# A change to a kernel

A Trainium2 kernel in raw Bass. Each change is traced through the code before it is run; then its result is given, and at the end why.

## The inputs

The reference program's inputs, by name, type and shape:

~~~text
x: float32 [16, 128, 256]
ctx_1024: float32 [16, 128, 256]
g_xattn: float32 [1]
g_ffn: float32 [1]
L0_xattn_wq: float32 [256, 256]
L0_xattn_bq: float32 [256]
L0_xattn_wk: float32 [256, 256]
L0_xattn_bk: float32 [256]
L0_xattn_wv: float32 [256, 256]
L0_xattn_bv: float32 [256]
L0_xattn_wo: float32 [256, 256]
L0_xattn_bo: float32 [256]
L0_ffn_ln_gamma: float32 [256]
L0_ffn_ln_beta: float32 [256]
L0_ffn_Wr: float32 [8, 256]
L0_ffn_W12: float32 [8, 2048, 256]
L0_ffn_W3: float32 [8, 256, 1024]
~~~

## The kernel

This version passes the check below. Parts that the changes do not touch are left out, as marked.

~~~python
from contextlib import ExitStack
import concourse.bass as bass
from concourse import mybir
F32 = mybir.dt.float32
F32R = mybir.dt.float32r
BF16 = mybir.dt.bfloat16
F16 = mybir.dt.float16
I32 = mybir.dt.int32
U32 = mybir.dt.uint32
ALU = mybir.AluOpType
ACT = mybir.ActivationFunctionType
AX_X = mybir.AxisListType.X
P = 128
SEQS, T, D = 16, 128, 256
H, HD = 16, 16
DC = D // P
SB = 2
XCUT = (0, 2, 6, 11, 16)
NSB = SEQS // SB
GH = 4
GPS = H // GH
NG = SB * GPS
E, K, FF = 8, 2, 1024
TOKENS = SEQS * T
CAP = -(-(-(-TOKENS * K * 5 // 4)) // E)
CT = CAP // P
ROW = D + E + 1
CHUNKS = ((0, 384), (384, 256))
FT = FF // P
CT0 = CHUNKS[0][1] // P
UNIT = 2048
NU = 3
VW = 3 * HD + 2
NEG = -3.0e38
PSCALE = 16384.0
EPS = 1e-5
CLAMP = 10000.0
CONSTS = 11 + 3 * E - 1
HR = P // HD
KM = 16 * HR // 2
LATE = 1.0e6
def gated_block(nc, x, ctxT, gates, biases, wqT, wkT, wvT, woT, bo, gamma, beta, wrT, w12T, w3T, out):
    with ExitStack() as top:
        def sem(name):
            return top.enter_context(nc.semaphore(name))
        def sb(stack, name, shape, dt):
            return stack.enter_context(nc.sbuf_tensor(name, shape, dt))
        buf = nc.dram_tensor("expert_rows", (E * CAP, ROW), F32).ap()
# ... lines 49 to 54 left out
        pa = ExitStack()
# ... lines 56 to 91 left out
        before = sb(pa, "before", [P, P], BF16)
# ... lines 93 to 100 left out
        mhalf = sb(pa, "mhalf", [P, SEQS], F32)
        xr = [sb(pa, f"xr{i}", [P, SB, ROW], F32) for i in range(2)]
        xnT = sb(pa, "xnT", [P, DC, SB * T], F32)
        st2 = sb(pa, "st2", [P, SB, 6], F32)
        mv2 = sb(pa, "mv2", [P, SB, 2], F32)
        lnv = sb(pa, "lnv", [P, SB], F32)
        lnr = sb(pa, "lnr", [P, SB], F32)
        lgc = sb(pa, "lgc", [P, SB, E], F32)
        lgs = sb(pa, "lgs", [P, SB, E], F32)
        lex = sb(pa, "lex", [P, SB, E], F32)
        lsm = sb(pa, "lsm", [P, SB], F32)
        lse = sb(pa, "lse", [P, SB], F32)
        lrc = sb(pa, "lrc", [P, SB], F32)
        top8 = sb(pa, "top8", [P, SB, 8], F32)
        topi = sb(pa, "topi", [P, SB, 8], U32)
        pick = sb(pa, "pick", [P, K, SB, E], F32)
        member = sb(pa, "member", [P, SEQS, E], BF16)
        late = sb(pa, "late", [P, SB, E], F32)
        slot = sb(pa, "slot", [P, SB, E], F32)
        pslot = sb(pa, "pslot", [P, K, SB, E], F32)
        two_e = sb(pa, "two_e", [P, E], F32)
        many = sb(pa, "many", [P, E], F32)
        many_e = sb(pa, "many_e", [P, E], F32)
        flagf = sb(pa, "flagf", [P, 1], F32)
        lower = sb(pa, "lower", [P, E, E], F32)
        many_l = sb(pa, "many_l", [P, E, E], F32)
        pastf = sb(pa, "pastf", [P, E], F32)
        slotu = [sb(pa, f"slotu{i}", [P, K * SB], U32) for i in range(2)]
        pa.close()
        pc = top
        wh0 = sb(pc, "wh0", [P, NU, UNIT], F32R)
        wl0 = sb(pc, "wl0", [P, NU, UNIT], F32R)
        wh1 = sb(pc, "wh1", [P, NU, UNIT], F32R)
        wl1 = sb(pc, "wl1", [P, NU, UNIT], F32R)
        bXh = [sb(pc, f"bXh{i}", [P, DC, CAP], F32R) for i in range(2)]
        bXl = [sb(pc, f"bXl{i}", [P, DC, CAP], F32R) for i in range(2)]
        hH = [sb(pc, f"hH{c}", [P, FT, w], F32R) for c, (_, w) in enumerate(CHUNKS)]
        hL = [sb(pc, f"hL{c}", [P, FT, w], F32R) for c, (_, w) in enumerate(CHUNKS)]
        sil = [sb(pc, f"sil{i}", [P, 384], F32) for i in range(2)]
        hF = [sb(pc, f"hF{i}", [P, 384], F32) for i in range(2)]
        ysc = [sb(pc, f"ysc{i}", [P, CT, D], F32) for i in range(2)]
        Wh, Wl = [wh0, wh1], [wl0, wl1]
        bank = [top.enter_context(nc.psum_tensor(f"bank{i}", [P, 512], F32)) for i in range(8)]
        S, Tb, O = bank[0:2], bank[2:4], bank[4:6]
        Xo, Xp = bank[6], bank[7]
        K0, Q0 = bank[4:6]
        orec = [O[i][:, 8 * VW:8 * VW + 8] for i in range(2)]
        Gb, Ub, Yb, Xc = bank[0:2], bank[2:4], bank[4:6], bank[6:8]
        ld_x = [sem(f"ld_x{i}") for i in range(len(XCUT) - 1)]
        ld_ctx = [sem(f"ld_ctx{i}") for i in range(2)]
        ld_wq, ld_wk, ld_wv, ld_wo, ld_wr = (sem(n) for n in ("ld_wq", "ld_wk", "ld_wv", "ld_wo", "ld_wr"))
        ld_b, ld_g, ld_c = sem("ld_b"), sem("ld_g"), sem("ld_c")
        ld_pad, st_x2 = sem("ld_pad"), sem("st_x2")
        ld_st = [sem(f"ld_st{i}") for i in range(2)]
        ld_rows = [sem(f"ld_rows{i}") for i in range(2)]
        ld_rows_rest = sem("ld_rows_rest")
        const_mem, pool_chain = sem("const_mem"), sem("pool_chain")
        pad_ok, ident_ok, const_ok, bias_ok = sem("pad_ok"), sem("ident_ok"), sem("const_ok"), sem("bias_ok")
        gates_ok, pool_ln1, pool_xbo = sem("gates_ok"), sem("pool_ln1"), sem("pool_xbo")
        dve_st, dve_mv1, dve_xn1 = sem("dve_st"), sem("dve_mv1"), sem("dve_xn1")
        pool_xc, pool_xn1 = sem("pool_xc"), sem("pool_xn1")
        pe_xT, act_xT, pe_q, act_qh, pe_k, act_kh = (sem(n) for n in ("pe_xT", "act_xT", "pe_q", "act_qh", "pe_k", "act_kh"))
        dve_kl, dve_ql = sem("dve_kl"), sem("dve_ql")
        km_zero, ld_km = [sem("km_zero0"), sem("km_zero1")], [sem("ld_km0"), sem("ld_km1")]
        pe_v, pe_bo, dve_bo, act_vf, act_v1, pool_vr, act_v2, pool_v3 = (sem(n) for n in ("pe_v", "pe_bo", "dve_bo", "act_vf", "act_v1", "pool_vr", "act_v2", "pool_v3"))
        pe_s, dve_max, act_exp = (sem(n) for n in ("pe_s", "dve_max", "act_exp"))
        pe_t, act_hi, dve_lo, pe_pv, dve_os, dve_rec, dve_on = (sem(n) for n in ("pe_t", "act_hi", "dve_lo", "pe_pv", "dve_os", "dve_rec", "dve_on"))
# ... lines 168 to 171 left out
        pool_sent = sem("pool_sent")
        dve_lgs, dve_mem, dve_wp, pe_rk, dve_rk, dve_idx = (sem(n) for n in ("dve_lgs", "dve_mem", "dve_wp", "pe_rk", "dve_rk", "dve_idx"))
        scattered = [sem(f"scattered{i}") for i in range(2)]
        pe_cnt, dve_cnt, flag_ok = sem("pe_cnt"), sem("dve_cnt"), sem("flag_ok")
# ... lines 176 to 183 left out
        R_CHAIN = 3
        C_CHAIN = 3
        R_SLOT = 3
        PIECES = 12
        QW = UNIT // 4
        def more_rows(flags, e):
            return ((flags >> e) & 1) > 0
        def turn_of(m, one):
            return (m, 0, SB) if one is None else (m + one, one, one + 1)
        def x_tile(i):
            return x_all[:, bass.ds(i * D, D)]
        block = top.enter_context(nc.Block())
        @block.sync
        def _(sp):
            def load_x(s):
                a, b = XCUT[s], XCUT[s + 1]
                sp.dma_start(xv[:, a:b, :], xrows[:, a:b, :]).then_inc(ld_x[s], 16)
            def load_w(dst, src, done):
                sp.dma_start(dst[:, :, :], src.rearrange("(c p) o -> p c o", p=P)).then_inc(done, 16)
            def load_ctx(n, par):
                sp.dma_start(cT[par][:, :, :], ctxT[:, bass.ds(n * SB * T, SB * T)].rearrange("(c p) t -> p c t", p=P))\
                  .then_inc(ld_ctx[par], 16)
            def load_stage(u, src):
                sp.dma_start(stage[u % 2][:, :], src).then_inc(ld_st[u % 2], 16)
# ... lines 208 to 214 left out
            def spread_keys(n, par, parts):
                sp.wait_ge(dve_kl, n + 1)
                for a in parts:
                    r = slice(a * HD, (a + 1) * HD)
                    sp.dma_start(kM[par][r, :, a:H:HR, :].bitcast(F32), k2[r, :, :, :].bitcast(F32)).then_inc(ld_km[a // GH], 16)
            def pad(experts):
                for e in experts:
                    sp.dma_start(buf[e * CAP:(e + 1) * CAP, :].rearrange("(j p) w -> p j w", p=P),
                                 padrow[:, :, :]).then_inc(ld_pad, 16)
# ... lines 224 to 237 left out
            def store_x2(n):
                sp.wait_ge(dve_x2, SB * n + SB)
                sp.dma_start(out[0:TOKENS, :].rearrange("(i p) d -> p i d", p=P)[:, bass.ds(n * SB, SB), :],
                             x_all[:, bass.ds(n * SB * D, SB * D)].rearrange("p (i d) -> p i d", d=D)).then_inc(st_x2, 16)
            def turn(n, par):
                sp.wait_ge(pe_v, n - 1)
                load_ctx(n, par)
                if isinstance(n, int) and n == 2:
                    pad(range(E // 2, E))
                    sp.dma_start(out[TOKENS:TOKENS + CAP, :].rearrange("(j p) d -> p j d", p=P),
                                 zrow[:, :].unsqueeze(1).to_broadcast([P, CT, D])).then_inc(ld_pad, 16)
                spread_keys(n, par, range(HR))
                store_x2(n - 2)
# ... lines 251 to 259 left out
            def w3_piece(e):
                return w3T[e].rearrange("(f p) d -> p f d", p=P)
            def load_rows(e, par):
                sp.dma_start(rows[par][:, :, :], buf[bass.ds(e * CAP, CAP), :].rearrange("(c p) w -> p c w", p=P))\
                  .then_inc(ld_rows[par], 16)
# ... lines 265 to 286 left out
            def fetch(e, par):
                if isinstance(e, int) and e < 2:
                    load_rows(e, par)
                    load_weights(e, par, (0, 1, 2))
                else:
                    load_weights(e, par, (0, 1))
                    sp.wait_ge(expert_added, e - 1)
                    load_rows(e, par)
                    load_weights(e, par, (2,))
# ... lines 296 to 300 left out
        def _(pool):
            chained = [0]
            def then(ins):
                chained[0] += 1
                ins.then_inc(pool_chain, 1)
                pool.wait_ge(pool_chain, chained[0])
# ... lines 307 to 320 left out
            def rstd1(a, b):
                pool.wait_ge(dve_mv1, b)
                then(pool.tensor_scalar(ve_all[:, a:b], mv_all[:, a:b, 1], EPS, None, ALU.add))
                pool.tensor_tensor(rs_all[:, a:b], ve_all[:, a:b], mhalf[:, a:b], ALU.pow).then_inc(pool_ln1, 1)
# ... lines 325 to 331 left out
            pool.wait_ge(ld_b, 16)
            pool.tensor_scalar(bq4[:, :], bqkv[:, 0, :], HD ** -0.5, None, ALU.mult).then_inc(bias_ok, 1)
            pool.memset(onesb[:, :], 1.0).then_inc(const_ok, 1)
            for v3 in V3:
                pool.memset(v3[:, :, :, 3 * HD:3 * HD + 1], 1.0).then_inc(const_ok, 1)
                pool.memset(v3[:, :, :, 3 * HD + 1:VW], 0.0).then_inc(const_ok, 1)
            for e in range(E):
                pool.memset(two_e[:, e:e + 1], float(2 ** e)).then_inc(const_ok, 1)
# ... lines 340 to 349 left out
            def values_rest(n, par):
                pool.wait_ge(act_v1, n + 1)
                pool.tensor_tensor(vr[:, :, :].rearrange(vh, d=HD), vf[:, :, :].rearrange(vh, d=HD), V3[par][:, :, :, 0:HD], ALU.subtract)\
                    .then_inc(pool_vr, 1)
            def values_third(n, par):
                pool.wait_ge(act_v2, n + 1)
                pool.tensor_tensor(V3[par][:, :, :, 2 * HD:3 * HD], vr[:, :, :].rearrange(vh, d=HD), V3[par][:, :, :, HD:2 * HD], ALU.subtract)\
                    .then_inc(pool_v3, 1)
            def residual(n, par, prev1):
                if prev1:
                    pool.wait_ge(dve_x2, SB * n - SB)
                pool.tensor_tensor(xbo[par][:, :, :], x_all[:, bass.ds(n * SB * D, SB * D)].rearrange("p (i d) -> p i d", d=D),
                                   tbo[:, :].unsqueeze(1).to_broadcast([P, SB, D]), ALU.add).then_inc(pool_xbo, 1)
            def normalize_inputs(n):
                pool.wait_ge(pe_xT, n)
                seqs = bass.ds(n * SB, SB)
                pool.tensor_tensor(xn1[:, :, :], x_all[:, bass.ds(n * SB * D, SB * D)].rearrange("p (i d) -> p i d", d=D),
                                   mv_all[:, seqs, 0].unsqueeze(2).to_broadcast([P, SB, D]), ALU.subtract).then_inc(pool_xc, 1)
                pool.wait_ge(pool_xc, n - 1)
                pool.tensor_tensor(xn1[:, :, :], xn1[:, :, :], rs_all[:, seqs].unsqueeze(2).to_broadcast([P, SB, D]), ALU.mult)\
                    .then_inc(pool_xn1, 1)
            def norm2(m, j):
                i = SB * m + j
                pool.wait_ge(dve_mv2, i + 1).then_inc(pool_passed, 1)
                pool.tensor_scalar(lnv[:, j:j + 1], mv2[:, j, 1:2], 1.0 + EPS, EPS * EPS, ALU.mult, ALU.add).then_inc(pool_rs2, 1)
                pool.wait_ge(pool_rs2, 2 * i + 1)
                pool.tensor_tensor(lnr[:, j:j + 1], lnv[:, j:j + 1], mhalf[:, 0:1], ALU.pow).then_inc(pool_rs2, 1)
            def normalize2(m, mpar, j, reuse):
# ... lines 378 to 380 left out
                r = xr[mpar][:, j, 0:D]
                pool.tensor_tensor(r, x_tile(i), mv2[:, j, 0:1].to_broadcast([P, D]), ALU.subtract).then_inc(pool_xg, 1)
                pool.wait_ge(pool_rs2, 2 * i + 2)
                pool.wait_ge(pool_xg, 3 * i + 1)
                pool.tensor_tensor(r, r, lnr[:, j:j + 1].to_broadcast([P, D]), ALU.mult).then_inc(pool_xg, 1)
                pool.wait_ge(pool_xg, 3 * i + 2)
                pool.tensor_tensor(r, r, gab[:, :], ALU.mult).then_inc(pool_xg, 1)
                pool.wait_ge(pool_xg, 3 * i + 3)
                pool.tensor_tensor(r, r, beb[:, :], ALU.add).then_inc(pool_xr, 1)
            def token_numbers(m, mpar):
                pool.tensor_copy(xr[mpar][:, :, D + E:ROW].bitcast(I32), tokid[:, bass.ds(m * SB, SB)].unsqueeze(2)).then_inc(pool_tok, 1)
            def rows_known(m, one=None):
                s, j0, j1 = turn_of(m, one)
                pool.wait_ge(pool_tok, m + 1).then_inc(pool_passed, 1)
                pool.wait_ge(dve_wp, s + 1).then_inc(pool_passed, 1)
                pool.wait_ge(dve_idx, s + 1).then_inc(pool_passed, 1)
            def scatter(mpar, r, j):
                c = r * SB + j
                pool.indirect_dma_start(out=buf, out_offset=bass.IndirectOffsetOnAxis(slotu[mpar][:, c:c + 1], 0),
                                        in_=xr[mpar][:, j, :], in_offset=None, bounds_check=E * CAP - 1,
                                        oob_is_err=False).then_inc(scattered[mpar], 16)
            def body(n, par, prev1, prev2, cur, nxt, nxt2, reuse):
                if prev1:
                    residual(n, par, prev1)
                    norm2(n - 1, 0)
                    normalize2(n - 1, 1 - par, 0, reuse)
                if nxt2:
                    normalize_inputs(n + 2)
                if prev1:
                    norm2(n - 1, 1)
                    normalize2(n - 1, 1 - par, 1, reuse)
                if nxt:
                    values_rest(n + 1, 1 - par)
                if prev2:
                    token_numbers(n - 2, par)
                    rows_known(n - 2)
                    for j in range(SB):
                        scatter(par, 0, j)
                if nxt:
                    values_third(n + 1, 1 - par)
                if prev2:
                    for j in range(SB):
                        scatter(par, 1, j)
# ... lines 424 to 464 left out
            def add_tile(e, par, c, done):
                pool.wait_ge(dve_ysc, CT * e + c + 1).then_inc(pool_passed, 1)
                pool.indirect_dma_start(out=out, out_offset=bass.IndirectOffsetOnAxis(rows[par][:, c, D + E:ROW].bitcast(U32), 0),
                                        in_=ysc[par][:, c, :], in_offset=None, bounds_check=TOKENS + CAP - 1,
                                        oob_is_err=True, compute_op=ALU.add).then_inc(done, 16)
            def add_rows(e, par):
                for c in range(CT0):
# ... lines 472 to 487 left out
        def _(act):
            act.dma_start(gate[:, :], gates.partition_broadcast(P)).then_inc(ld_g, 16)
            act.dma_start(bqkv[:, :, :], biases).then_inc(ld_b, 16)
            def exps_of_logits(m, one=None):
                s, j0, j1 = turn_of(m, one)
                act.wait_ge(dve_lgs, s + 1)
                act.activation(lex[:, j0:j1, :], lgs[:, j0:j1, :], ACT.Exp).then_inc(act_ex, 1)
            def x2_columns(m, bank, one=None):
                s, j0, j1 = turn_of(m, one)
                act.wait_ge(pe_x2T, s + 1)
                act.activation(xnT[:, :, j0 * T:j1 * T], bank[:, 0:DC * (j1 - j0) * T].rearrange("p (c t) -> p c t", c=DC), ACT.Copy)\
                   .then_inc(act_x2T, 1)
            def input_columns(n):
                act.wait_ge(pe_xT, n + 1)
                act.activation(xT[:, :, :], Xp[:, :].rearrange("p (c t) -> p c t", c=DC), ACT.Copy, scale=HD ** -0.5).then_inc(act_xT, 1)
            def queries(n, par, bank):
                act.wait_ge(pe_q, n + 1)
                for t in range(DC):
                    act.activation(q2[par][:, 0, t, :], bank[:, t * SB * T:(t + 1) * SB * T], ACT.Identity, bias=bq4[:, t:t + 1])\
                       .then_inc(act_qh, 1)
            def keys(n, bank):
                act.wait_ge(pe_k, n + 1)
                if n > 0:
                    for half in ld_km:
                        act.wait_ge(half, KM * n)
                for t in range(DC):
                    act.activation(k2[:, 0, t, :], bank[:, t * SB * T:(t + 1) * SB * T], ACT.Identity, bias=bqkv[:, 1, t:t + 1])\
                       .then_inc(act_kh, 1)
            def values(n, bank):
                act.wait_ge(pe_v, n + 1)
                if n > 0:
                    act.wait_ge(pool_v3, n)
                act.activation(vf[:, :, :], bank[:, :].rearrange("p (b d) -> p b d", d=D), ACT.Copy).then_inc(act_vf, 1)
            def values1(n, par):
                act.wait_ge(act_vf, n + 1)
                act.activation(V3[par][:, :, :, 0:HD], vf[:, :, :].rearrange("p b (h d) -> p b h d", d=HD), ACT.Copy).then_inc(act_v1, 1)
            def values2(n, par):
                act.wait_ge(pool_vr, n + 1)
                act.activation(V3[par][:, :, :, HD:2 * HD], vr[:, :, :].rearrange("p b (h d) -> p b h d", d=HD), ACT.Copy).then_inc(act_v2, 1)
            def output_columns(i, bank):
                act.wait_ge(pe_oT, i + 1)
                act.activation(oT[:, :, :], bank[:, 0:D].rearrange("p (c t) -> p c t", c=DC), ACT.Copy).then_inc(act_oT, 1)
            def exps(G, g, early):
                act.wait_ge(dve_max, G + 1)
                if not early:
                    act.wait_ge(pe_t, G - 1)
                for h in range(GH):
                    ins = act.activation(p32[g % 2][:, h, :], S[g % 2][:, h * T:(h + 1) * T], ACT.Exp, bias=nm[g % 2][:, h:h + 1])
                ins.then_inc(act_exp, 1)
            def high_probs(G, g, early):
                act.wait_ge(pe_t, G + 1)
                if not early:
                    act.wait_ge(pe_pv, G - 1)
                act.activation(pT[g % 2][:, 0, :, :], Tb[g % 2][:, :].rearrange("p (h t) -> p h t", h=GH), ACT.Copy, scale=PSCALE).then_inc(act_hi, 1)
            def body(n, par, prev1, prev2, cur, nxt):
                for g in range(NG):
                    G = NG * n + g
                    if g == 7 and nxt:
                        values(n + 1, Xp)
                        values1(n + 1, 1 - par)
                    if (cur and g >= 2) or (prev1 and g < 2):
                        high_probs(G - 2, g % 2, not prev1 and g < 4)
                    if g == 0 and prev1:
                        output_columns(SB * (n - 1), Xo)
                    elif g == 2 and prev2:
                        x2_columns(n - 2, Xo)
                    elif g == 3 and nxt:
                        keys(n + 1, Xp)
                    if cur:
                        exps(G, g, not prev1 and g < 2)
                    if g == 0 and cur:
                        values2(n, par)
                    if g == 0 and nxt:
                        input_columns(n + 1)
                    elif g == 4 and prev2:
                        exps_of_logits(n - 2)
                    if g == 4 and prev1:
                        output_columns(SB * (n - 1) + 1, Xo)
                    if g == 4 and nxt:
                        queries(n + 1, 1 - par, Xp)
            def zero_low_keys(quarter):
                act.activation(kM[1][:, 1, quarter * GH:(quarter + 1) * GH, :].rearrange("p h (a t) -> p (h a) t", t=P),
                               ident32[:, :].unsqueeze(1).to_broadcast([P, 2 * GH, P]), ACT.Copy, scale=0.0).then_inc(km_zero[1], 1)
            act.wait_ge(ld_g, 16)
            act.activation(tg[:, :], gate[:, :], ACT.Tanh).then_inc(gates_ok, 1)
            act.wait_ge(ld_b, 16)
            act.wait_ge(ident_ok, 1)
            act.activation(kM[0][:, 1, :, :].rearrange("p h (a t) -> p (h a) t", t=P),
                           ident32[:, :].unsqueeze(1).to_broadcast([P, 2 * H, P]), ACT.Copy, scale=0.0).then_inc(km_zero[0], 1)
            zero_low_keys(0)
            keys(0, K0)
# ... lines 579 to 608 left out
            def stage_uses(i, par, k):
                s = (par + k) % 2
                return 3 * i + sum(1 for pp_, kk in ((0, 0), (0, 1), (0, 2), (1, 0), (1, 1), (1, 2))
                                   if (pp_ + kk) % 2 == s and (pp_, kk) <= (par, k))
            def high(i, par, q12):
                k, q = q12 // 4, q12 % 4
                s = (par + k) % 2
                if q == 0:
                    act.wait_ge(ld_st[s], 16 * stage_uses(i, par, k))
                act.activation(Wh[par][:, k, q * QW:(q + 1) * QW], stage[s][:, q * QW:(q + 1) * QW], ACT.Copy)\
                    .then_inc(act_wh, 1)
            def rows_high(e, par, a):
                c, d = a // 2, a % 2
                o, w = CHUNKS[c]
                act.wait_ge(pe_bT, 4 * e + a + 1)
                act.activation(bXh[par][:, d, o:o + w], Xc[a % 2][:, 0:w], ACT.Copy).then_inc(act_bh, 1)
            def hidden_high(e, j):
                c, f = j // FT, j % FT
                w = CHUNKS[c][1]
                act.wait_ge(dve_h, 16 * e + j + 1)
                act.activation(hH[c][:, f, :], hF[j % 2][:, 0:w], ACT.Copy).then_inc(act_hh, 1)
# ... lines 630 to 684 left out
        def _(dve):
            def stats1(a, b):
                for i in range(a, b):
                    if i in XCUT:
                        dve.wait_ge(ld_x[XCUT.index(i)], 16)
                    dve.bn_stats(st_all[:, i, :], xv[:, i, :]).then_inc(dve_st, 1)
                for i in range(a, b):
                    dve.wait_ge(dve_st, i + 1)
                    dve.bn_aggr(mv_all[:, i, :], st_all[:, i, :]).then_inc(dve_mv1, 1)
            def normalize_inputs(n):
                if not (isinstance(n, int) and n == 0):
                    dve.wait_ge(pe_xT, n)
                for j in range(SB):
                    i = SB * n + j
                    dve.tensor_scalar(xn1[:, j, :], x_tile(i), mv_all[:, bass.ds(i, 1), 0], rs_all[:, bass.ds(i, 1)],
                                      ALU.subtract, ALU.mult).then_inc(dve_xn1, 1)
            def stats2(m, j):
                i = SB * m + j
                dve.wait_ge(dve_x2, i + 1)
                dve.bn_stats(st2[:, j, :], x_tile(i)).then_inc(dve_st2, 1)
                dve.wait_ge(dve_st2, i + 1).then_inc(dve_passed, 1)
                if i >= SB:
                    dve.wait_ge(pool_xg, 3 * (i - SB) + 1)
                dve.bn_aggr(mv2[:, j, :], st2[:, j, :]).then_inc(dve_mv2, 1)
            def normalize2(j):
                m, mpar = NSB - 1, (NSB - 1) % 2
                i = SB * m + j
                dve.wait_ge(pool_rs2, 2 * i + 2)
                dve.wait_ge(scattered[mpar], 16 * K * SB * (m // 2))
                r = xr[mpar][:, j, 0:D]
                dve.scalar_tensor_tensor(r, x_tile(i), mv2[:, j, 0:1], gab[:, :], ALU.subtract, ALU.mult).then_inc(dve_xg, 1)
                dve.wait_ge(dve_xg, j + 1)
                dve.scalar_tensor_tensor(r, r, lnr[:, j:j + 1], beb[:, :], ALU.mult, ALU.add).then_inc(dve_xr, 1)
            def clip_logits(m, bank, one=None):
                s, a, b = turn_of(m, one)
                dve.wait_ge(pe_lg, s + 1)
                dve.tensor_scalar(lgc[:, a:b, :], bank[:, 0:(b - a) * E].rearrange("p (j e) -> p j e", e=E), -CLAMP, CLAMP, ALU.max, ALU.min)\
                   .then_inc(dve_lg, 1)
            def sort_logits(m, one=None):
                s, a, b = turn_of(m, one)
                dve.wait_ge(dve_lg, s + 1).then_inc(dve_passed, 1)
                for j in range(a, b):
                    ins = dve.max(top8[:, j, :], lgc[:, j, :])
                ins.then_inc(dve_c, 1)
            def shift_logits(m, one=None):
                s, a, b = turn_of(m, one)
                dve.wait_ge(dve_c, C_CHAIN * s + 1)
                dve.tensor_tensor(lgs[:, a:b, :], lgc[:, a:b, :], top8[:, a:b, 0:1].to_broadcast([P, b - a, E]), ALU.subtract)\
                   .then_inc(dve_lgs, 1)
            def sum_exps(m, one=None):
                s, a, b = turn_of(m, one)
                dve.wait_ge(act_ex, s + 1)
                dve.tensor_reduce(lsm[:, a:b], lex[:, a:b, :], AX_X, ALU.add).then_inc(dve_r, 1)
            def guard_sum(m, one=None):
                s, a, b = turn_of(m, one)
                dve.wait_ge(dve_r, R_CHAIN * s + 1)
                dve.tensor_scalar(lse[:, a:b], lsm[:, a:b], 1e-12, None, ALU.add).then_inc(dve_r, 1)
            def invert_sum(m, one=None):
                s, a, b = turn_of(m, one)
                dve.wait_ge(dve_r, R_CHAIN * s + 2)
                dve.reciprocal(lrc[:, a:b], lse[:, a:b]).then_inc(dve_r, 1)
            def sort_experts(m, one=None):
                s, a, b = turn_of(m, one)
                dve.wait_ge(dve_c, C_CHAIN * s + 1).then_inc(dve_passed, 1)
                for j in range(a, b):
                    ins = dve.max_index(topi[:, j, :], top8[:, j, :], lgc[:, j, :])
                ins.then_inc(dve_c, 1)
            def pick_experts(m, one=None):
                s, a, b = turn_of(m, one)
                dve.wait_ge(dve_c, C_CHAIN * s + 2)
                dve.tensor_tensor(pick[:, :, a:b, :], iota8[:, :].unsqueeze(1).unsqueeze(1).to_broadcast([P, K, b - a, E]),
                                  topi[:, a:b, 0:K].rearrange("p j r -> p r j").unsqueeze(3).to_broadcast([P, K, b - a, E]), ALU.is_equal)\
                   .then_inc(dve_c, 1)
            def members(m, one=None):
                s, a, b = turn_of(m, one)
                dve.wait_ge(dve_c, C_CHAIN * s + 3)
                dve.tensor_tensor(member[:, SB * m + a:SB * m + b, :], pick[:, 0, a:b, :], pick[:, 1, a:b, :], ALU.add).then_inc(dve_mem, 1)
            def gate_columns(m, mpar, one=None):
                s, a, b = turn_of(m, one)
                dve.wait_ge(dve_r, R_CHAIN * s + 3)
                dve.scalar_tensor_tensor(xr[mpar][:, a:b, D:D + E], lex[:, a:b, :], tg[:, 1:2],
                                         lrc[:, a:b].unsqueeze(2).to_broadcast([P, b - a, E]), ALU.mult, ALU.mult).then_inc(dve_wp, 1)
            def shifted_logits(m, bank, one=None):
                clip_logits(m, bank, one)
                sort_logits(m, one)
                shift_logits(m, one)
            def all_probs(m, mpar, one=None):
                sum_exps(m, one)
                guard_sum(m, one)
                invert_sum(m, one)
                gate_columns(m, mpar, one)
            def choose_experts(m, one=None):
                sort_experts(m, one)
                pick_experts(m, one)
                members(m, one)
            def slots(m, mpar, bank, one=None, probs_between=False):
                s, a, b = turn_of(m, one)
                dve.wait_ge(pe_rk, s + 1)
                rk = bank[:, 0:(b - a) * E].rearrange("p (j e) -> p j e", e=E)
                dve.tensor_tensor(late[:, a:b, :], rk, limit[:, :].unsqueeze(1).to_broadcast([P, b - a, E]), ALU.is_ge).then_inc(dve_rk, 1)
                if probs_between:
                    invert_sum(m, one)
                dve.wait_ge(dve_rk, R_SLOT * s + 1)
                dve.scalar_tensor_tensor(slot[:, a:b, :], late[:, a:b, :], LATE, rk, ALU.mult, ALU.add).then_inc(dve_rk, 1)
                dve.wait_ge(dve_rk, R_SLOT * s + 2)
                dve.tensor_tensor(pslot[:, :, a:b, :], pick[:, :, a:b, :], slot[:, a:b, :].unsqueeze(1).to_broadcast([P, K, b - a, E]), ALU.mult)\
                   .then_inc(dve_rk, 1)
                if probs_between:
                    gate_columns(m, mpar, one)
                dve.wait_ge(dve_rk, R_SLOT * s + 3)
                with nc.allow_low_precision(reason="whole numbers, one of the eight summands is not zero"):
                    dve.tensor_reduce(slotu[mpar][:, :].rearrange("p (r j) -> p r j", j=SB)[:, :, a:b], pslot[:, :, a:b, :], AX_X, ALU.add)\
                       .then_inc(dve_idx, 1)
            def largest(G, g):
                dve.wait_ge(pe_s, G + 1)
                dve.tensor_reduce(nm[g % 2][:, :], S[g % 2][:, :].rearrange("p (h t) -> p h t", t=T), AX_X, ALU.max, negate=True)\
                   .then_inc(dve_max, 1)
            def low_probs(G, g):
                dve.wait_ge(act_hi, G + 1)
                dve.scalar_tensor_tensor(pT[g % 2][:, 1, :, :], Tb[g % 2][:, :].rearrange("p (h t) -> p h t", h=GH), PSCALE,
                                         pT[g % 2][:, 0, :, :], ALU.mult, ALU.subtract).then_inc(dve_lo, 1)
            def heads_out(kk, k, early):
                ob = O[k % 2][:, 0:8 * VW].rearrange("p (h w) -> p h w", w=VW)
                dve.wait_ge(pe_pv, 2 * kk + 2)
                if not early:
                    dve.wait_ge(dve_on, kk)
                dve.tensor_reduce(osum[:, :, :], ob[:, :, 0:3 * HD].rearrange("p h (c d) -> p h d c", d=HD), AX_X, ALU.add)\
                   .then_inc(dve_os, 1)
                dve.reciprocal(orec[k % 2], ob[:, :, 3 * HD]).then_inc(dve_rec, 1)
                dve.wait_ge(dve_os, kk + 1)
                dve.wait_ge(dve_rec, kk + 1)
                return ob
            def heads_scale(kk, k, seq_before):
                if k % 2 == 0 and seq_before is not None:
                    dve.wait_ge(pe_oT, seq_before + 1)
                dve.tensor_tensor(oN[:, (k % 2) * P:(k % 2 + 1) * P].rearrange("p (h d) -> p h d", d=HD), osum[:, :, :],
                                  orec[k % 2].unsqueeze(2).to_broadcast([P, 8, HD]), ALU.mult).then_inc(dve_on, 1)
            def gated(n, par, b, bank):
                i = SB * n + b
                dve.wait_ge(pe_y, i + 1)
                dve.wait_ge(pool_xbo, n + 1)
                dve.scalar_tensor_tensor(x_tile(i), bank[:, 0:D], tg[:, 0:1], xbo[par][:, b, :], ALU.mult, ALU.add).then_inc(dve_x2, 1)
            def keys_low(n, bank):
                dve.wait_ge(act_kh, DC * (n + 1))
                for t in range(DC):
                    ins = dve.scalar_tensor_tensor(k2[:, 1, t, :], bank[:, t * SB * T:(t + 1) * SB * T], bqkv[:, 1, t:t + 1],
                                                   k2[:, 0, t, :].bitcast(F32), ALU.add, ALU.subtract)
                ins.then_inc(dve_kl, 1)
            def queries_low(n, par, bank):
                dve.wait_ge(act_qh, DC * (n + 1))
                for t in range(DC):
                    ins = dve.scalar_tensor_tensor(q2[par][:, 1, t, :], bank[:, t * SB * T:(t + 1) * SB * T], bq4[:, t:t + 1],
                                                   q2[par][:, 0, t, :].bitcast(F32), ALU.add, ALU.subtract)
                ins.then_inc(dve_ql, 1)
            def body(half, par, prev1, prev2, prev3, cur, nxt):
                n = 2 * half + par
                HPS = 2 * SB
                for g in range(NG):
                    G = NG * n + g
                    routed = n - 2 if prev2 else None
                    if g in (2, 6) and prev1:
                        gated(n - 1, 1 - par, g // 4, Xo)
                    if g == 4 and prev2:
                        clip_logits(routed, Xo)
                    elif g == 6 and prev2:
                        sort_experts(routed)
                    if cur:
                        largest(G, g)
                    if g == 3 and nxt:
                        keys_low(n + 1, Xp)
                    elif g == 5 and nxt:
                        queries_low(n + 1, 1 - par, Xp)
                    if g == 5 and prev2:
                        sum_exps(routed)
                    if g == 4 and prev2:
                        sort_logits(routed)
                    elif g == 5 and prev2:
                        guard_sum(routed)
                    if g == 4 and prev2:
                        shift_logits(routed)
                    elif g == 5 and prev2:
                        invert_sum(routed)
                    elif g == 6 and prev2:
                        pick_experts(routed)
                    if g == 1 and cur and not prev1:
                        zero_keys(1, 0, 0)
                    if g in (4, 6) and cur and not prev1:
                        stats1(*XCUT[g // 2:g // 2 + 2])
                    if g in (1, 3) and prev1:
                        k = 2 + g // 2
                        heads_out(HPS * (n - 1) + k, k, False)
                        heads_scale(HPS * (n - 1) + k, k, SB * (n - 1))
                    if g in (5, 7) and cur:
                        k = (g - 5) // 2
                        heads_out(HPS * n + k, k, not prev1 and k == 0)
                        heads_scale(HPS * n + k, k, SB * n - 1 if prev1 else None)
                    if (cur and g >= 2) or (prev1 and g < 2):
                        low_probs(G - 2, g % 2)
                    if g == 6 and prev2:
                        members(routed)
                        gate_columns(routed, par)
                    if g in (2, 6) and prev1:
                        stats2(n - 1, g // 4)
                    if g == 7 and prev2:
                        slots(routed, par, Xo)
            def zero_keys(par, part, half):
                dve.tensor_scalar(kM[par][:, part, half * H // 2:(half + 1) * H // 2, :].rearrange("p h (a t) -> p (h a) t", t=P),
                                  ident32[:, :].unsqueeze(1).to_broadcast([P, H, P]), 0.0, None, ALU.mult).then_inc(km_zero[par], 1)
            dve.wait_ge(ident_ok, 1)
            zero_keys(0, 0, 0)
            zero_keys(0, 0, 1)
            stats1(0, SB)
            dve.wait_ge(pool_ln1, 1)
            normalize_inputs(0)
            dve.wait_ge(ld_b, 16)
# ... lines 900 to 910 left out
            dve.wait_ge(pe_bo, 1)
            dve.tensor_tensor(bob[:, :], bob[:, :], Xo[:, 0:D], ALU.add).then_inc(dve_bo, 1)
            body(0, 1, True, False, False, True, True)
            body(1, 0, True, True, False, True, True)
# ... lines 915 to 948 left out
            dve.wait_ge(dve_cnt, 1)
            dve.tensor_tensor(many_e[:, :], many[:, :], two_e[:, :], ALU.mult).then_inc(dve_cnt, 1)
            dve.wait_ge(dve_cnt, 2)
            dve.tensor_reduce(flagf[:, :], many_e[:, :], AX_X, ALU.add).then_inc(dve_cnt, 1)
            dve.wait_ge(dve_cnt, 3)
            dve.tensor_copy(flag[:, :], flagf[:, :]).then_inc(flag_ok, 1)
            dve.tensor_tensor(many_l[:, :, :], many[:, :].unsqueeze(1).to_broadcast([P, E, E]), lower[:, :, :], ALU.mult).then_inc(dve_cnt, 1)
            dve.wait_ge(dve_cnt, 4)
            dve.tensor_reduce(pastf[:, :], many_l[:, :, :], AX_X, ALU.add).then_inc(dve_cnt, 1)
            dve.wait_ge(dve_cnt, 5)
            dve.tensor_copy(past[:, :], pastf[:, :]).then_inc(flag_ok, 1)
            def stage_uses(i, par, k):
                s = (par + k) % 2
                return 3 * i + sum(1 for pp_, kk in ((0, 0), (0, 1), (0, 2), (1, 0), (1, 1), (1, 2))
                                   if (pp_ + kk) % 2 == s and (pp_, kk) <= (par, k))
            def low(i, par, q12):
                k, q = q12 // 4, q12 % 4
                s = (par + k) % 2
                if q == 0:
                    dve.wait_ge(ld_st[s], 16 * stage_uses(i, par, k))
                dve.wait_ge(act_wh, PIECES * (2 * i + par) + q12 + 1)
                cols = slice(q * QW, (q + 1) * QW)
                dve.tensor_tensor(Wl[par][:, k, cols], stage[s][:, cols], Wh[par][:, k, cols].bitcast(F32), ALU.subtract)\
                   .then_inc(dve_wl, 1)
            def rows_low(e, par, a):
                c, d = a // 2, a % 2
                o, w = CHUNKS[c]
                dve.wait_ge(act_bh, 4 * e + a + 1)
                dve.tensor_tensor(bXl[par][:, d, o:o + w], Xc[a % 2][:, 0:w], bXh[par][:, d, o:o + w].bitcast(F32), ALU.subtract)\
                   .then_inc(dve_bl, 1)
# ... lines 979 to 985 left out
            def steps(i, par, c, last, first):
                e = 2 * i + par
                w = CHUNKS[c][1]
                for f in range(FT + 1):
                    j = c * FT + f
                    if f < FT:
                        dve.wait_ge(act_sil, 16 * e + j + 1)
                        if not first or j >= 2:
                            dve.wait_ge(act_hh, 16 * e + j - 1)
                            dve.wait_ge(dve_hl, 16 * e + j - 1)
                        dve.tensor_tensor(hF[j % 2][:, 0:w], sil[j % 2][:, 0:w], Ub[j % 2][:, 0:w], ALU.mult).then_inc(dve_h, 1)
                    if f >= 1:
                        jj = j - 1
# ... lines 999 to 1010 left out
            def weigh(e, par, t, first):
                if t == 0 and not (isinstance(e, int) and e < 2):
                    dve.wait_ge(expert_added, e - 1)
                dve.wait_ge(pe_out, CT * e + t + 1)
                dve.tensor_scalar(ysc[par][:, t, :], Yb[(par + t) % 2][:, 0:D], rows[par][:, t, bass.ds(D + e, 1)], None, ALU.mult)\
                   .then_inc(dve_ysc, 1)
# ... lines 1017 to 1050 left out
        def _(pe):
# ... lines 1052 to 1062 left out
            def queries(n, bank):
                pe.wait_ge(act_xT, n + 1)
                if bank is Xp:
                    pe.wait_ge(dve_kl, n + 1)
                for t in range(DC):
                    for c in range(DC):
                        ins = nc.tensor.matmul(bank[:, t * SB * T:(t + 1) * SB * T], wq[:, c, t * P:(t + 1) * P], xT[:, c, :],
                                               start=(c == 0), stop=(c == DC - 1))
                ins.then_inc(pe_q, 1)
            def keys(n, par, bank, use):
                pe.wait_ge(ld_ctx[par], 16 * use)
                if bank is Xp:
                    pe.wait_ge(act_xT, n + 1)
                for t in range(DC):
                    for c in range(DC):
                        ins = nc.tensor.matmul(bank[:, t * SB * T:(t + 1) * SB * T], wk[:, c, t * P:(t + 1) * P], cT[par][:, c, :],
                                               start=(c == 0), stop=(c == DC - 1))
                ins.then_inc(pe_k, 1)
            def values(n, par, bank):
                for b in range(SB):
                    for c in range(DC):
                        ins = nc.tensor.matmul(bank[:, b * D:(b + 1) * D], cT[par][:, c, b * T:(b + 1) * T], wv[:, c, :],
                                               start=(c == 0), stop=(c == DC - 1))
                ins.then_inc(pe_v, 1)
            def x2_columns(m, mpar, bank, one=None):
                s, j0, j1 = turn_of(m, one)
                if one is None:
                    pe.wait_ge(pool_xr, SB * m + SB)
                else:
                    pe.wait_ge(dve_xr, one + 1)
                for c in range(DC):
                    for j in range(j0, j1):
                        k = c * (j1 - j0) + j - j0
                        ins = nc.tensor.transpose(bank[:, k * T:(k + 1) * T], xr[mpar][:, j, c * P:(c + 1) * P], ident32[:, :])
                ins.then_inc(pe_x2T, 1)
            def logits(m, bank, one=None):
                s, j0, j1 = turn_of(m, one)
                pe.wait_ge(act_x2T, s + 1)
                for j in range(j0, j1):
                    for c in range(DC):
                        ins = nc.tensor.matmul(bank[:, (j - j0) * E:(j - j0 + 1) * E], xnT[:, c, j * T:(j + 1) * T], wr[:, c, :],
                                               start=(c == 0), stop=(c == DC - 1))
                ins.then_inc(pe_lg, 1)
            def ranks(m, bank, one=None):
# ... lines 1107 to 1113 left out
                for j in range(1, w):
                    nc.tensor.matmul(rk[:, j:w, :], onesb[:, :], member[:, first:first + w - j, :], start=False, stop=False)
                nc.tensor.matmul(rk, before[:, :], member[:, first:first + w, :], start=False, stop=True).then_inc(pe_rk, 1)
            def scores(G, g, n, par, early):
                b, hq = g // GPS, g % GPS
# ... lines 1119 to 1130 left out
            def prob_columns(G, g, early):
                pe.wait_ge(act_exp, G + 1)
                if not early:
                    pe.wait_ge(dve_lo, G - 1)
                for h in range(GH):
                    ins = nc.tensor.transpose(Tb[g % 2][:, h * T:(h + 1) * T], p32[g % 2][:, h, :], ident32[:, :])
                ins.then_inc(pe_t, 1)
            def weigh_values(G, g, n, par, early):
                b, hq, k = g // GPS, g % GPS, g // 2
                if g == 0:
                    pe.wait_ge(pool_v3, n + 1)
                if g % 2 == 0 and not early:
                    pe.wait_ge(dve_on, 2 * SB * n + k - 1)
                pe.wait_ge(dve_lo, G + 1)
                for h in range(GH):
                    o = ((g % 2) * GH + h) * VW
                    for s in range(2):
                        ins = nc.tensor.matmul(O[k % 2][:, o:o + VW], pT[g % 2][:, s, h, :], V3[par][:, b, GH * hq + h, :],
                                               start=(s == 0), stop=(s == 1))
                ins.then_inc(pe_pv, 1)
            def output_columns(i, bank):
                pe.wait_ge(dve_on, 2 * i + 2)
                for c in range(DC):
                    ins = nc.tensor.transpose(bank[:, c * T:(c + 1) * T], oN[:, c * P:(c + 1) * P], ident32[:, :])
                ins.then_inc(pe_oT, 1)
            def project_out(i, bank):
                pe.wait_ge(act_oT, i + 1)
                for c in range(DC):
                    ins = nc.tensor.matmul(bank[:, 0:D], oT[:, c, :], wo[:, c, :], start=(c == 0), stop=(c == DC - 1))
                ins.then_inc(pe_y, 1)
            def body(n, par, prev1, prev2, prev3, cur, nxt, use):
                for g in range(NG):
                    G = NG * n + g
                    if cur:
                        scores(G, g, n, par, not prev1 and g < 2)
                    if (cur and g >= 2) or (prev1 and g < 2):
                        prob_columns(G - 2, g % 2, not prev1 and g < 4)
                    if nxt:
                        if g == 0:
                            input_columns(n + 1, False, not prev1)
                        elif g == 2:
                            keys(n + 1, 1 - par, Xp, use)
                        elif g == 4:
                            queries(n + 1, Xp)
                        elif g == 6:
                            pe.wait_ge(dve_ql, n + 2)
                            values(n + 1, 1 - par, Xp)
                    if g == 1 and prev1:
                        project_out(SB * (n - 1), Xo)
                    elif g == 2 and prev2:
                        pe.wait_ge(dve_x2, SB * (n - 1) + 1)
                        x2_columns(n - 2, par, Xo)
                    elif g == 3 and prev2:
                        logits(n - 2, Xo)
                    elif g == 4 and prev1:
                        if prev2:
                            pe.wait_ge(dve_lg, n - 1)
                        else:
                            pe.wait_ge(dve_x2, SB * (n - 1) + 1)
                        output_columns(SB * (n - 1) + 1, Xo)
                    elif g == 5 and prev1:
                        project_out(SB * (n - 1) + 1, Xo)
                    if g == 7 and not prev1:
                        bias_through_output()
                    if cur and g >= 3:
                        weigh_values(G - 3, g - 3, n, par, not prev1 and g < 7)
                    elif prev1 and g < 3:
                        weigh_values(G - 3, NG + g - 3, n - 1, 1 - par, False)
                    if g == 0 and prev1:
                        if prev3:
                            pe.wait_ge(dve_rk, R_SLOT * (n - 3) + 2)
                        elif prev2:
                            pe.wait_ge(dve_x2, SB * (n - 1))
                        else:
                            pe.wait_ge(dve_bo, 1)
                        output_columns(SB * (n - 1), Xo)
                    if g == 7 and prev2:
                        pe.wait_ge(dve_x2, SB * n)
                        ranks(n - 2, Xo)
            def bias_through_output():
                pe.wait_ge(ld_wo, 16)
                pe.wait_ge(ld_b, 16)
                pe.wait_ge(act_vf, 1)
                for c in range(DC):
                    ins = nc.tensor.matmul(Xo[:, 0:D], bqkv[:, 2, c:c + 1].to_broadcast([P, P]), wo[:, c, :], start=(c == 0), stop=(c == DC - 1))
                ins.then_inc(pe_bo, 1)
            def keep_running(bank, n):
                for _ in range(n):
                    nc.tensor.transpose(bank[:, 0:P], ident32[:, :], ident32[:, :])
# ... lines 1220 to 1229 left out
            pe.wait_ge(ld_wr, 16)
            body(1, 1, True, False, False, True, True, 2)
            body(2, 0, True, True, False, True, True, 2)
            body(3, 1, True, True, True, True, True, 3)
            for i in range(2, NSB // 2 - 1):
                body(2 * i, 0, True, True, True, True, True, i + 1)
                body(2 * i + 1, 1, True, True, True, True, True, i + 2)
            body(NSB - 2, 0, True, True, True, True, True, NSB // 2)
            body(NSB - 1, 1, True, True, True, True, False, None)
            first, second = SEQS - 2, SEQS - 1
            G = NG * NSB
            prob_columns(G - 2, 0, False)
            pe.wait_ge(act_vf, NSB)
            output_columns(first, Xp)
            weigh_values(G - 3, NG - 3, NSB - 1, 1, False)
            prob_columns(G - 1, 1, False)
            project_out(first, Xp)
            weigh_values(G - 2, NG - 2, NSB - 1, 1, False)
            pe.wait_ge(dve_rk, R_SLOT * (NSB - 3) + 2)
            x2_columns(NSB - 2, 0, Xo)
            weigh_values(G - 1, NG - 1, NSB - 1, 1, False)
            logits(NSB - 2, Xo)
            pe.wait_ge(dve_x2, first + 1)
            output_columns(second, Xp)
            pe.wait_ge(dve_lg, NSB - 1)
            ranks(NSB - 2, Xo)
            project_out(second, Xp)
            for one, bk in ((0, S[0]), (1, S[1])):
                pe.wait_ge(act_exp, G - 1 + one)
                x2_columns(NSB - 1, 1, bk, one)
                logits(NSB - 1, bk, one)
                pe.wait_ge(dve_lg, NSB + one)
                ranks(NSB - 1, bk, one)
            pe.wait_ge(dve_idx, NSB + 1)
            for j in range(SEQS):
                ins = nc.tensor.matmul(Xo[:, 0:E], onesb[:, :], member[:, j, :], start=(j == 0), stop=(j == SEQS - 1))
            ins.then_inc(pe_cnt, 1)
# ... lines 1267 to 1278 left out
            def three(out_ap, parts, start, stop):
                (ah, al), (bh, bl) = parts
                nc.tensor.matmul(out_ap, ah, bh, start=start, stop=False)
                nc.tensor.matmul(out_ap, ah, bl, start=False, stop=False)
                return nc.tensor.matmul(out_ap, al, bh, start=False, stop=stop)
# ... lines 1284 to 1311 left out
            def down(e, par, c, t, parts):
                o = t * P - CHUNKS[c][0]
                for f in parts:
                    if t in (0, CT0):
                        pe.wait_ge(dve_hl, 16 * e + FT * c + f + 1)
                    ins = three(Yb[(par + t) % 2][:, 0:D],
                                ((hH[c][:, f, o:o + P], hL[c][:, f, o:o + P]),
                                 (Wh[par][:, DC, f * D:(f + 1) * D], Wl[par][:, DC, f * D:(f + 1) * D])), f == 0, f == FT - 1)
                if FT - 1 in parts:
                    ins.then_inc(pe_out, 1)
            def output_bank(e, t, first):
                if not first or t >= 2:
                    pe.wait_ge(dve_ysc, CT * e + t - 1)
# ... lines 1325 to 1354 left out
def kernel(**inputs):
# ... lines 1356 to 1375 left out
    for name, v in ops.items():
        v = _np.ascontiguousarray(v)
        arrays[f"in_{name}"] = v
        args.append(nc.dram_tensor(f"in_{name}", v.shape, _mybir.dt.from_np(v.dtype), kind="ExternalInput").ap())
    args.append(nc.dram_tensor("out_tokens", (TOKENS + CAP, D), _mybir.dt.float32, kind="ExternalOutput").ap())
# ... lines 1381 to 1384 left out
~~~

## The check

Each version is built for the chip and then run in the instruction-level simulator with its race detector on. The run must end, and the outputs must be finite and agree with the reference within bounds. A version can fail by a data race, a semaphore race, a deadlock, NaN or inf, wrong values, a read of memory that it has not written, or a refusal by the build. The simulator fills memory that was never written with NaN and refuses most reads of bytes that still belong to an earlier tile.

## Change 1, to the kernel above

~~~diff
--- before.py
+++ after.py
@@ -116,7 +116,6 @@
         pick = sb(pa, "pick", [P, K, SB, E], F32)
         member = sb(pa, "member", [P, SEQS, E], BF16)
         late = sb(pa, "late", [P, SB, E], F32)
-        slot = sb(pa, "slot", [P, SB, E], F32)
         pslot = sb(pa, "pslot", [P, K, SB, E], F32)
         two_e = sb(pa, "two_e", [P, E], F32)
         many = sb(pa, "many", [P, E], F32)
@@ -144,6 +143,7 @@
         S, Tb, O = bank[0:2], bank[2:4], bank[4:6]
         Xo, Xp = bank[6], bank[7]
         K0, Q0 = bank[4:6]
+        slot = O[0][:, 8 * VW + 16:8 * VW + 16 + SB * E].rearrange("p (j e) -> p j e", e=E)
         orec = [O[i][:, 8 * VW:8 * VW + 8] for i in range(2)]
         Gb, Ub, Yb, Xc = bank[0:2], bank[2:4], bank[4:6], bank[6:8]
         ld_x = [sem(f"ld_x{i}") for i in range(len(XCUT) - 1)]
@@ -542,11 +542,11 @@
             def body(n, par, prev1, prev2, cur, nxt):
                 for g in range(NG):
                     G = NG * n + g
+                    if (cur and g >= 2) or (prev1 and g < 2):
+                        high_probs(G - 2, g % 2, not prev1 and g < 4)
                     if g == 7 and nxt:
                         values(n + 1, Xp)
                         values1(n + 1, 1 - par)
-                    if (cur and g >= 2) or (prev1 and g < 2):
-                        high_probs(G - 2, g % 2, not prev1 and g < 4)
                     if g == 0 and prev1:
                         output_columns(SB * (n - 1), Xo)
                     elif g == 2 and prev2:
@@ -874,11 +874,13 @@
                         k = 2 + g // 2
                         heads_out(HPS * (n - 1) + k, k, False)
                         heads_scale(HPS * (n - 1) + k, k, SB * (n - 1))
+                    if g == 7 and cur:
+                        low_probs(G - 2, g % 2)
                     if g in (5, 7) and cur:
                         k = (g - 5) // 2
                         heads_out(HPS * n + k, k, not prev1 and k == 0)
                         heads_scale(HPS * n + k, k, SB * n - 1 if prev1 else None)
-                    if (cur and g >= 2) or (prev1 and g < 2):
+                    if (cur and 2 <= g < 7) or (prev1 and g < 2):
                         low_probs(G - 2, g % 2)
                     if g == 6 and prev2:
                         members(routed)
~~~

### Trace

1. The hunks, in order.
   - `slot` [P, SB, E] F32 leaves SBUF.
   - `slot` becomes a view of `O[0]` (`bank[4]`), columns 416 to 431: `VW` = 50, so 8·50+16 = 416, plus SB·E = 16.
   - ACT `body`: `high_probs` goes ahead of `values`/`values1` at g == 7 (`pe_t`, `pe_pv`, `act_hi`; Tb, pT).
   - DVE `body`: at g == 7 `low_probs` goes ahead of `heads_out`/`heads_scale` (`act_hi`, `dve_lo`). The later call is narrowed to 2 <= g < 7, so each group still gets one call.

2. Legality and bytes. The stt writing `slot` reads `late` (SBUF) and `rk` (PSUM) and writes F32 to PSUM. The `pslot` multiply reads `pick` (SBUF) and `slot` (PSUM). One PSUM tensor input each and 4-byte writes: the Trainium skill's PSUM page allows both. Columns 416–431 miss `orec` (400–407) and the value sums (0–399). DVE writes `slot[:, a:b, :]` before reading it, with a wait on `dve_rk` between. Closed.

3. ACT swap: can g == 7 lock? `high_probs(8n+5)` waits `pe_t` >= 8n+6, from `prob_columns` at PE g = 7, and `pe_pv` >= 8n+4, from `weigh_values` at PE g = 6. Printed PE lines on that path need `act_exp`, `dve_lo`, `dve_ql`, none of which come from `values(n+1)`. No cycle in the printed lines.

4. DVE swap: `low_probs(8n+5)` waits `act_hi` >= 8n+6, which step 3 supplies without needing `heads_out` k = 1. `heads_out` then waits `pe_pv` >= 2(4n+1)+2 = 8n+4, met by PE g = 6. No lock. The consequence is that `dve_lo` = 8n+6 is signalled earlier, before the heads work.

5. Who else uses bank 4? `weigh_values` writes `O[k % 2]`, k = g // 2: groups 0, 1, 4, 5 go to `O[0]`. `slots` runs at DVE g = 7 and waits `pe_rk`. Take n = 2, the first body with prev2: `slots(0)`. PE at g = 7 issues `weigh_values(20, 4)`, k = 2, into `O[0]`, then `ranks(0, Xo)` with `pe_rk`. Does the first collide with `slots`? The skill's TensorE page states that matmuls complete in program order, so `pe_rk` covers group 20. Closed on that side.

6. What about group 21, also k = 2 and `O[0]`? It is issued in body n = 3 at g = 0: `weigh_values(G - 3, NG + g - 3, ...)` with G = 24, g = 5. Its waits: `if g == 0` no; `if g % 2 == 0 and not early` no, as 5 is odd, so no `dve_on`. Only `pe.wait_ge(dve_lo, G + 1)`, that is 22. `low_probs(21)` is DVE g = 7 of body 2, ahead of `slots(0)`. So that wait says nothing of `slots`.

7. Does an earlier PE item order it? `prob_columns(22)` waits `act_exp` >= 23 and `dve_lo` >= 21: both precede `slots(0)`. `scores` and `input_columns` are partly left out; among their visible producers are `exps`, `values` and Pool's `normalize_inputs`, none of which waits on `slots(0)`. The PE wait that would help, `pe.wait_ge(dve_rk, R_SLOT * (n - 3) + 2)`, stands after `weigh_values` in g == 0; at n = 3 it is 2, which covers the `slot` write but not the `pslot` read.

8. So after `ranks(0)`, PE goes through scores, four transposes and then eight matmuls into bank 4, columns 200–399. DVE meanwhile does `late`, writes `slot` in bank 4, waits, then reads it for `pslot`. The bytes are disjoint, all four quadrants are shared. The skill's PSUM page says two engines on one bank and quadrant collide even at different columns, and the hardware does not arbitrate. The finding: nothing printed orders them.

9. A middle trip n = 4: `slots(2)` against group 37, `dve_lo` >= 38 only; the same. Last, n = 7: `slots(5)` against `weigh_values(61)` in the tail, after `output_columns(first, Xp)` waiting `dve_on` >= 30, signalled before `slots(5)` on DVE; still open. Tail `slots` follow `ranks` behind all weighing, so those are covered.

10. Weighing: the two reorderings hold, and the view's shape and dtype hold. The move into `O[0]` leaves DVE accesses unordered with PE writes of group 8n+5. The expected first failure is a PSUM bank conflict in body 2 or 3; the values themselves would stay correct, so no numeric symptom ranks ahead. An unseen wait in `scores` or `input_columns` is the only way out.

Verdict before the run: it fails with a data race (chance of passing: 7 in 100).

### Result

The version failed with a data race.

~~~text
PsumBankConflict: PSUM bank conflict (core 0): DVE WRITE(bank4) and the earlier PE WRITE(bank4) both use PSUM bank 4, partitions 0-31, and nothing orders them: the earlier instruction is PE instruction #465 and engine DVE is only synchronized with PE instructions through #445.
Prior Instruction I-5474 :  PE Matmult out=[dt.float32@bank4_set+350:[[512, 128], [1, 50]]] in=[dt.bfloat16@V3_0_set+1150:[[1600, 128], [1, 50]], dt.float16@pT1_set+896:[[1024, 128], [1, 128]]] start_tensor_calc=False stop_tensor_calc=True tile_size=(128, 128) tile_position=(0, 0)  update:S[pe_pv]++1
Current Instruction I-2937 : DVE TensorScalarPtr wait:S[dve_rk]>=1 out=[dt.float32@bank4_set+416:[[512, 128], [1, 16]]] in=[dt.float32@late_set:[[16, 128], [1, 16]], 1000000, dt.float32@bank6_set:[[512, 128], [1, 16]]] op0=AluOpType.mult reverse0=False op1=AluOpType.add reverse1=False apply_transpose=False is_tensor_scalar_addr=False is_scalar_tensor_tensor=True is_tensor_tensor_scan=False negate_second_output=False  update:S[dve_rk]++1
~~~

## Trying a fix

Steps 6 to 8 found this. PE #465, writing from column 350, is the last matmul of group 21; the `slot` write at 416 has DVE synchronized only through #445. The repair tried here holds that group until `pslot` has read `slot`, also in the tail of step 9.

~~~diff
--- before.py
+++ after.py
@@ -1198,4 +1198,6 @@
                         weigh_values(G - 3, g - 3, n, par, not prev1 and g < 7)
                     elif prev1 and g < 3:
+                        if g == 0 and prev3:
+                            pe.wait_ge(dve_rk, R_SLOT * (n - 3) + 3)
                         weigh_values(G - 3, NG + g - 3, n - 1, 1 - par, False)
                     if g == 0 and prev1:
@@ -1244,4 +1246,5 @@
             pe.wait_ge(act_vf, NSB)
             output_columns(first, Xp)
+            pe.wait_ge(dve_rk, R_SLOT * (NSB - 3) + 3)
             weigh_values(G - 3, NG - 3, NSB - 1, 1, False)
             prob_columns(G - 1, 1, False)
~~~

The third `dve_rk` step of each turn is the `pslot` multiply, the last access to `slot`, so both waits put group 5 of the trip before behind it: 3 at n = 3, 18 in the tail. `slots` needs only `pe_rk` and earlier work, already issued, so no cycle appears. The old waits for +2 become redundant. The remaining risk is an order that the two reorderings removed and that left-out lines relied on. Chance of passing: 91 in 100.

The patched version passed the check.

The pass confirms that waiting for the third `dve_rk` step before group 5 of the trip before removes the conflict, with both reorderings and the PSUM `slot` kept; the patched version was not run on a chip. It cures the fault and gives up the overlap of those eight matmuls with `slots` up to the `pslot` multiply; only the reduction into `slotu` may still overlap them. The tail wait guards the same hazard, but no run tested it alone. No further printed place needs one.

## Why change 1 failed

The Trainium skill's PSUM page decides the case: two engines in one bank and quadrant collide even at disjoint columns, and nothing arbitrates. A chip would be harmed whenever the two accesses overlap in time. Before the change `slot` lay in SBUF, which PE cannot write, so `slots` and the weighing shared no bank. The old place of `low_probs` at g == 7 also stood before `slots`, so that reordering is not the cause.

The trace in hindsight. The forecast was right. Steps 6 to 8 decided it: `dve_lo` >= 22 lets the group pass, and no printed wait ties it to `slots(0)`. The recounts 416, 22, 37, 38 and 30 agree with the code.

Step 10 has one statement that is false for a chip, "the values themselves would stay correct": the PSUM page says a colliding VectorE write is mostly dropped and colliding readers mostly get wrong data. No values of the failing run are shown.

Step 7 rested on `scores`, which is partly left out, and on PE's `input_columns`, which is left out whole, not partly as the step says. The message settles that doubt: it says that nothing orders the two. Step 8 omits the `input_columns(4)` call between the four transposes and the eight matmuls, which does not change its finding.

The middle and last trips of step 9 were not run in the failing version. Steps 3 and 4 hold, as the patched version keeps both reorderings and passes.

To carry over. When a scratch tile moves from SBUF into spare columns of a PSUM bank, check every other engine's access to that bank and quadrant for a wait on both sides, whichever columns they use.
